# A change to a kernel

A Trainium2 kernel in raw Bass. Each change is traced through the code before it is run; then its result is given, and at the end why.

## The inputs

From the reference program:

~~~python
kernel_name = 'mk_prb_d2_jaxref_r8_0c3c84'
~~~

The reference program's inputs, by name, type and shape:

~~~text
L0_attn_x: float32 [8, 512, 128]
L0_attn_Q: float32 [64, 128, 16]
L0_attn_K: float32 [64, 128, 16]
L0_attn_V: float32 [64, 128, 16]
L0_attn_W: float32 [128, 64, 16]
L0_ffn_router_weight: float32 [32, 128]
L0_ffn_e_score_bias: float32 [32]
L0_ffn_gate_up_proj: float32 [32, 128, 128]
L0_ffn_down_proj: float32 [32, 128, 64]
L0_ffn_shared_gate_w: float32 [128, 128]
L0_ffn_shared_up_w: float32 [128, 128]
L0_ffn_shared_down_w: float32 [128, 128]
L1_attn_norm_w: float32 [128]
L1_attn_Wq: float32 [128, 128]
L1_attn_Wk: float32 [128, 64]
L1_attn_Wv: float32 [128, 64]
L1_attn_Wo: float32 [128, 128]
L1_attn_gate: float32 []
L1_attn_log_temperature: float32 []
L1_ffn_qweights: int32 [6, 128, 128]
L1_ffn_scales: float32 [6, 128, 8]
L1_ffn_biases: float32 [6, 128]
L1_ffn_lora_a: float32 [6, 32, 128]
L1_ffn_lora_b: float32 [6, 128, 32]
L1_ffn_ln_gamma: float32 [3, 128]
L1_ffn_ln_beta: float32 [3, 128]
~~~

## The kernel

This version passes the check below. Parts that the changes do not touch are left out, as marked.

~~~python
from contextlib import ExitStack
import concourse.bass as bass
from concourse import mybir
F32 = mybir.dt.float32
F32R = mybir.dt.float32r
BF16 = mybir.dt.bfloat16
I32 = mybir.dt.int32
U32 = mybir.dt.uint32
ACT = mybir.ActivationFunctionType
ALU = mybir.AluOpType
AX = mybir.AxisListType.X
P = 128
B, T, D = 8, 512, 128
TILES = T // P
H0, DQ = 16, 64
PAIRS = H0 // 2
E, I, TOPK = 32, 64, 6
UNITS = 1 + E // 2
# ... lines 19 to 24 stand in the diff
EPS_L2 = 1e-12
NORM_MIN = 1e-12
NEG = -1e30
GONE = -3e38
TAKEN = 3e38
SCALE0 = (DQ / D) / DQ
OUT0 = 1.0 / H0
G = 4
ROUNDS0 = B * PAIRS
# ... lines 34 to 41 left out
VHALVES = H0 * DQ // 512
FILLS = TILES * VHALVES
# ... lines 44 to 47 left out
HALF = 1280
# ... lines 49 to 55 left out
        self.eng, self.sem, self.base, self.n = eng, sem, base, 0
    def step(self, ins):
        ins.then_inc(self.sem, 1)
        self.n += 1
        self.eng.wait_ge(self.sem, self.base + self.n)
        return self
def build(nc, a, out_dram):
    with ExitStack() as ctx:
        def sb(name, shape, dt=F32):
            return ctx.enter_context(nc.sbuf_tensor(name, shape, dt))
        def sem(name):
            return ctx.enter_context(nc.semaphore(name))
        x_all = sb("x_all", [P, B, TILES, D])
        v_all = sb("v_all", [P, TILES, H0 * DQ])
        with ExitStack() as first:
            wqkv_hi = first.enter_context(nc.sbuf_tensor("wqkv_hi", [P, 3, PAIRS, P], F32R))
            with ExitStack() as raw:
                wqkv_raw = raw.enter_context(nc.sbuf_tensor("wqkv_raw", [P, 3, PAIRS, P], F32))
# ... lines 74 to 79 stand in the diff
        down_hi = sb("down_hi", [P, UNITS, D], F32R)
        w_out0 = sb("w_out0", [P, PAIRS, D])
        with ExitStack() as raw:
# ... lines 83 to 85 left out
        ebias = sb("ebias", [P, E])
        wqkv1 = sb("wqkv1", [P, QKV1])
        norm_w = sb("norm_w", [P, 1])
# ... lines 89 to 95 stand in the diff
        ln_g = sb("ln_g", [P, BLOCKS])
        ln_b = sb("ln_b", [P, BLOCKS])
        ident = sb("ident", [P, P])
# ... lines 99 to 114 left out
            hm_third = units.enter_context(nc.sbuf_tensor("hm_third", [P, 2, T], F32R))
        probs = sb("probs", [P, 2 * HALF])
        xn = probs[:, 2 * T:3 * T].rearrange("p (t d) -> p t d", d=D)
        sg_third = probs[:, 3 * T:4 * T]
# ... lines 119 to 133 left out
        spread = crow[:, 0, :].rearrange("p (t d) -> p t d", d=D)
# ... lines 135 to 141 left out
        with ExitStack() as first:
            gu_hi = first.enter_context(nc.sbuf_tensor("gu_hi", [P, UNITS, 2 * P], F32R))
            with ExitStack() as raw:
                gu_raw = raw.enter_context(nc.sbuf_tensor("gu_raw", [P, UNITS, 2 * P], F32))
            gu_lo = first.enter_context(nc.sbuf_tensor("gu_lo", [P, UNITS, 2 * P], F32R))
        room0 = sb("room0", [P, UNITS * 2 * P])
        room1 = sb("room1", [P, UNITS * 2 * P])
        mv_b = mv[:, :, :].rearrange("p (b t) s -> p b t s", t=TILES)
        rstd_b = rstd[:, :].rearrange("p (b t) -> p b t", t=TILES)
        flat_pt = pt[:, :, :, :, :].rearrange("p h j t q -> p (h j t q)")
        flat_yt = yt[:, :, :].rearrange("p n t -> p (n t)")
        flat_crow = crow[:, :, :].rearrange("p n t -> p (n t)")
        flat_rrow = rrow[:, :, :].rearrange("p n t -> p (n t)")
        qw = flat_crow[:, 0:NLIN * D].rearrange("p (n d) -> p n d", n=NLIN).bitcast(I32)
# ... lines 156 to 163 stand in the diff
        xn1 = [rows(room[g][:, 0:T]) for g in range(G)]
        ht = [room[g][:, T:2 * T] for g in range(G)]
        gt = [room[g][:, 2 * T:3 * T] for g in range(G)]
# ... lines 167 to 172 left out
        psum = ctx.enter_context(nc.psum_tensor("psum", [P, 8, 512], F32))
        bank = [psum[:, i, :] for i in range(8)]
# ... lines 175 to 209 left out
        def copied1(n):
            return ROUNDS0 + n - n // G
# ... lines 212 to 216 left out
        lora_loaded = sem("lora_loaded")
# ... lines 218 to 226 left out
        rw_hi_ready = sem("rw_hi_ready")
        rw_lo_ready = sem("rw_lo_ready")
        gu_hi_ready = sem("gu_hi_ready")
# ... lines 230 to 236 stand in the diff
        rstd_ready = sem("rstd_ready")
        row_ready = sem("row_ready")
        tr_done = sem("tr_done")
# ... lines 240 to 253 left out
        v_done = sem("v_done")
        v_taken = sem("v_taken")
# ... lines 256 to 271 left out
        rinv0_copied = sem("rinv0_copied")
        rinv0_stored = sem("rinv0_stored")
        rrow0_loaded = [sem(f"rrow0_loaded{i}") for i in range(RROWS)]
        y_divided = sem("y_divided")
        y_done = sem("y_done")
        y_ready = sem("y_ready")
# ... lines 278 to 280 left out
        hm_ready = sem("hm_ready")
# ... lines 282 to 286 left out
        down_done = sem("down_done")
# ... lines 288 to 325 left out
        def turned_rows1(k):
            return pt1 if k % 2 else pt
# ... lines 328 to 335 left out
        def low_wait(eng, n):
            b, u = n // UNITS, n % UNITS
            if u in POOL_LO:
# ... lines 339 to 345 stand in the diff
        WQKV_PIECES = [(slice(0, 2), slice(0, 1)), (slice(2, 3), slice(0, PAIRS)), (slice(0, 2), slice(1, 2)), (slice(0, 2), slice(2, PAIRS))]
        late_loads = [
            (down_raw[:, :, :], a["down"]), (w_out0[:, :, :], a["w_out0"]),
            (wqkv1[:, :], a["wqkv1"]), (norm_w[:, :], a["norm_w"]), (wo1[:, :], a["wo1"]),
            (gate1[:, :], a["gate1"].partition_broadcast(P)), (temp1[:, 0:1], a["temp1"].partition_broadcast(P)),
# ... lines 351 to 357 stand in the diff
        @block.sync
        def _(sp):
            def load_x(b):
                sp.dma_start(x_all[:, b, :, :], x_v[b, :, :, :]).then_inc(x_loaded[b], 16)
            wqkv_v = a["wqkv"].rearrange("p (a b n) -> p a b n", a=3, n=P)
            load_x(0)
            for i, (ab, pairs) in enumerate(WQKV_PIECES):
                sp.dma_start(wqkv_raw[:, ab, pairs, :], wqkv_v[:, ab, pairs, :]).then_inc(wqkv_loaded[i], 16)
                if i == 1:
                    sp.dma_start(rw_raw, a["router"]).then_inc(router_loaded, 16)
            sp.dma_start(ebias[:, :], a["ebias"].partition_broadcast(P)).then_inc(ebias_loaded, 16)
            sp.dma_start(gu_raw[:, :, :], a["gu"]).then_inc(gu_loaded, 16)
            for dst, src in late_loads:
                sp.dma_start(dst, src).then_inc(w_loaded, 16)
            for b in range(1, B):
                load_x(b)
            def store_weights(b):
                sp.wait_ge(combt_ready, b + 1)
                sp.dma_start(weights[b, :, :].rearrange("e (t q) -> (e t) q", q=P), combt).then_inc(combt_stored, 16)
                sp.wait_ge(combt_stored, 16 * (b + 1))
            def spread_weights(b, u):
                m = b * (UNITS - 1) + u - 1
                if m >= CROWS:
                    sp.wait_ge(hm_ready, m - CROWS + 1)
                for h in range(2):
                    sp.dma_start(crow[h * I:(h + 1) * I, m % CROWS, :],
                                 weights[b, 2 * (u - 1) + h, :].partition_broadcast(I)).then_inc(crow_loaded[m % CROWS], 16)
            def store_sums(b):
                sp.wait_ge(rinv0_copied, b + 1)
                sp.dma_start(sums[b, :, :, :].rearrange("p h (t q) -> (p h t) q", q=P), rinv0_rows).then_inc(rinv0_stored, 16)
            def spread_sums0(b, p):
                n = b * PAIRS + p
                if n >= RROWS:
                    sp.wait_ge(y_divided, n - RROWS + 1)
                for h in range(2):
                    sp.dma_start(rrow[h * DQ:(h + 1) * DQ, n % RROWS, :], sums[b, p, h, :].partition_broadcast(DQ)).then_inc(rrow0_loaded[n % RROWS], 16)
            for b in range(B):
# ... lines 395 to 399 left out
                sp.wait_ge(rinv0_stored, 16 * (b + 1))
                for u in range(2, UNITS):
                    if u + CROWS < UNITS:
# ... lines 403 to 419 stand in the diff
            for half in range(2):
                t = slice(*LAST_TILES[half])
                sp.wait_ge(rows_ready, B + half)
                sp.dma_start(out_v[B - 1, :, t, :], x_all[:, B - 1, t, :]).then_inc(stored, 16)
            sp.wait_ge(stored, 16 * (B + 1))
        @block.gpsimd
        def _(pool):
            setup = Chain(pool, pool_setup, 0)
            pool.memset(mhalf[:, :], -0.5).then_inc(pool_setup, 1)
            setup.n += 1
            setup.step(pool.memset(ident[:, :], 0.0))
            pool.affine_select(out=ident[:, :], in_=ident[:, :], compare_op=ALU.not_equal, fill=1.0, base=0,
                               pattern=[[-1, P]], channel_multiplier=1).then_inc(ident_ready, 1)
            def inv_sqrt0(b):
                s = slice(b * TILES, (b + 1) * TILES)
                pool.wait_ge(var_ready, b + 2)
                pool.tensor_tensor(rstd[:, s], var[:, s], mhalf[:, s], ALU.pow).then_inc(rstd_ready, 1)
            def causal_pieces(later, hide, k):
                for h in range(P // k):
                    rows_h = slice(h * k, (h + 1) * k)
                    setup.step(pool.affine_select(out=later[rows_h, :, :], in_=later[rows_h, :, :], compare_op=ALU.is_ge, fill=1.0,
                                                  base=0, pattern=[[-k, P // k], [1, P]], channel_multiplier=-1))
                    setup.step(pool.affine_select(out=hide[rows_h, :], in_=hide[rows_h, :], compare_op=ALU.not_equal, fill=NEG,
                                                  base=0, pattern=[[-1, k]], channel_multiplier=1))
            setup.step(pool.memset(later0[:, :, :], 0.0))
            setup.step(pool.memset(hide0[:, :], 0.0))
# ... lines 446 to 451 left out
            def spread_sums1(n):
                pool.wait_ge(rinv_ready, ROUNDS0 + 2 * n + 2)
# ... lines 454 to 458 left out
            def divide_pair(b, p):
                n = b * PAIRS + p
                pool.wait_ge(rrow0_loaded[n % RROWS], 32 * (n // RROWS + 1))
                pool.wait_ge(y_ready, n + 1)
                pool.tensor_tensor(yt[:, p, :], yt[:, p, :], rrow[:, n % RROWS, :], ALU.mult).then_inc(y_divided, 1)
            def low_part(b, u):
                pool.wait_ge(hi_ready, b * UNITS + u + 1)
# ... lines 466 to 479 left out
            def second_layer_ones():
                setup.step(pool.memset(bias_on[:, :], 0.0))
                for part in range(3):
                    setup.step(pool.memset(bias_on[32 * part:32 * part + 1, :], 1.0))
            def bias_part(part):
                pool.wait_ge(w1_loaded, W1_LOADS)
                rest = slice(32 * part, 32 * part + 32) if part else slice(0, P)
                for k in range(part):
                    if k:
                        setup.step(pool.tensor_copy(bias_bf[rest, :, :], bias_raw[rest, :, :]))
                    setup.step(pool.tensor_tensor(bias_raw[rest, :, :], bias_raw[rest, :, :], bias_bf[rest, :, :], ALU.subtract))
                setup.step(pool.tensor_copy(bias_bf[rest, :, :], bias_raw[rest, :, :]))
            def second_layer_weights():
                for part in range(3):
# ... lines 494 to 502 stand in the diff
                setup.step(pool.tensor_tensor(rstd[:, s], var[:, s], mhalf[:, s], ALU.pow))
                pool.tensor_tensor(nmr[:, s], nmean[:, s], rstd[:, s], ALU.mult)
                setup.step(pool.tensor_tensor(rsmall[:, 1, s], rstd[:, s], rstd[:, s], ALU.mult))
                setup.step(pool.tensor_tensor(rsmall[:, 1, s], rsmall[:, 1, s], mv[:, s, 1], ALU.mult))
                setup.step(pool.tensor_scalar(rsmall[:, 1, s], rsmall[:, 1, s], EPS_RMS, None, ALU.add))
                pool.tensor_tensor(rsmall[:, 0, s], rsmall[:, 1, s], mhalf[:, s], ALU.pow).then_inc(x1_rstd_ready, 1)
# ... lines 509 to 517 left out
            for k in range(len(DOWN_PIECES)):
                split_down(k)
            for b in range(B):
# ... lines 521 to 530 stand in the diff
                    s = slice((n0 + g) * TILES, (n0 + g + 1) * TILES)
                    pool.wait_ge(var1_ready, (q * BLOCKS + k) * G + g + 1)
                    setup.step(pool.tensor_tensor(rstd[:, s], var[:, s], mhalf[:, s], ALU.pow))
                    pool.tensor_tensor(nmr[:, s], nmean[:, s], rstd[:, s], ALU.mult).then_inc(nmr_ready, 1)
                def add_rows1(g):
                    pool.wait_ge(tr1_done[g], q + 1)
                    pool.tensor_tensor(xn1[g], xn1[g], x_all[:, n0 + g, :, :], ALU.add).then_inc(xr_ready[g], 1)
                def inv_norms(g, half):
                    c = slice(half * TILES // 2 * (H1 + KV1), (half + 1) * TILES // 2 * (H1 + KV1))
                    pool.wait_ge(ss1_ready, n0 + g + 1)
                    pool.tensor_tensor(rn1[:, g, c], ss1[:, g, c], mhalf[:, 0:TILES // 2 * (H1 + KV1)], ALU.pow).then_inc(rn1_ready, 1)
                def norm_qk(g):
                    pool.wait_ge(rn1_ready, 2 * (n0 + g) + 2)
                    rn = rn1[:, g, :].rearrange("p (t h) -> p t h", t=TILES)
                    setup.step(pool.tensor_tensor(rn[:, :, 0:H1], rn[:, :, 0:H1], temp1[:, 1:2].unsqueeze(1).to_broadcast([P, TILES, H1]), ALU.mult))
                    qv = qkv1[g][:, :, 0:H1 * HD1].rearrange("p t (h d) -> p t h d", d=HD1)
                    kv = qkv1[g][:, :, H1 * HD1:QK].rearrange("p t (h d) -> p t h d", d=HD1)
                    pool.tensor_tensor(qv, qv, rn[:, :, 0:H1].unsqueeze(3).to_broadcast([P, TILES, H1, HD1]), ALU.mult)
                    kn_v = kn1[g].rearrange("p t (h r d) -> p t h r d", r=H1 // KV1, d=HD1)
                    for r in range(H1 // KV1):
                        last = pool.tensor_tensor(kn_v[:, :, :, r, :], kv,
                                                  rn[:, :, H1:H1 + KV1].unsqueeze(3).to_broadcast([P, TILES, KV1, HD1]), ALU.mult)
# ... lines 553 to 589 left out
                for g in range(G):
# ... lines 591 to 593 left out
                    if g < G - 1:
                        pool.wait_ge(rrow_ready, n0 + g + 1)
                        pool.wait_ge(y_ready, copied1(n0 + g + 1))
                        pool.tensor_tensor(y1t[g], y1t[g], rrow[:, 0, :], ALU.mult).then_inc(y_divided, 1)
        @block.scalar
        def _(act):
# ... lines 600 to 603 left out
            def high_wqkv(i):
                ab, pairs = WQKV_PIECES[i]
                act.wait_ge(wqkv_loaded[i], 16)
                act.activation(wqkv_hi[:, ab, pairs, :], wqkv_raw[:, ab, pairs, :], ACT.Copy).then_inc(wqkv_hi_ready, 1)
            high_wqkv(0)
            for half in range(2):
                c = slice(half * T // 2, (half + 1) * T // 2)
                act.wait_ge(tr_done, half + 1)
                act.activation(xt_hi[:, 0, c], bank[4 + half][:, 0:T // 2], ACT.Copy).then_inc(xt_hi_ready, 1)
            act.wait_ge(router_loaded, 16)
            act.activation(rw_hi, rw_raw, ACT.Copy).then_inc(rw_hi_ready, 1)
            high_wqkv(1)
            high_wqkv(2)
            def split_gu(k):
                u = GU_PIECES[k]
                act.wait_ge(gu_loaded, 16)
                act.activation(gu_hi[:, u, :], gu_raw[:, u, :], ACT.Copy).then_inc(gu_hi_ready, 1)
            def second_layer_weights():
# ... lines 622 to 630 stand in the diff
            def copy_xt(b):
                act.wait_ge(tr_done, b + 2)
                act.activation(xt_hi[:, b % 2, :], bank[4], ACT.Copy).then_inc(xt_hi_ready, 1)
            def exps(rnd, c):
                act.wait_ge(max_ready, max_count(rnd, c))
                for t in CHUNKS[c]:
                    for h in range(2):
                        w, o, s = P * (t + 1), SCORE_COL[t], slice(h * TILES + t, h * TILES + t + 1)
                        last = act.activation(probs[:, h * HALF + PROB[t]:h * HALF + PROB[t] + w], bank[score_bank(rnd, c) + h][:, o:o + w],
                                              ACT.Exp, bias=mneg[:, s], accum_out=rsum[:, rnd % 2, s])
                last.then_inc(exp_done, 1)
            def next_exps(rnd, h):
# ... lines 643 to 645 left out
                o, s = h * HALF + PROB[t], slice(h * TILES + t, h * TILES + t + 1)
                last = act.activation(probs[:, o:o + T], bank[score_bank(rnd, 0) + h], ACT.Exp, bias=mneg[:, s], accum_out=rsum[:, rnd % 2, s])
                if h:
                    last.then_inc(exp_done, 1)
            def take_values(b, fills):
                for f in fills:
                    t, half = f // VHALVES, f % VHALVES
                    act.wait_ge(v_done, b * FILLS + f + 1)
                    act.activation(v_all[:, t, half * 512:(half + 1) * 512], value_bank(b, f), ACT.Copy).then_inc(v_taken, 1)
            def round_q(n, scale):
                act.wait_ge(qk_done, n * 2 + 1)
                act.activation(qk_hi[:, n % 2, 0, :], qk_banks(n)[0], ACT.Copy, scale=scale).then_inc(qk_hi_ready, 1)
            def round_k(n):
                act.wait_ge(qk_done, n * 2 + 2)
                act.activation(qk_hi[:, n % 2, 1, :], qk_banks(n)[1], ACT.Copy).then_inc(qk_hi_ready, 1)
            def take_tile1(rnd):
                act.wait_ge(turned, turn_count(rnd, 4))
                act.activation(pt[:, :, 0:2, 1, :], turn_bank(rnd, 4).rearrange("p (h j q) -> p h j q", h=2, q=P), ACT.Copy).then_inc(pt4_ready, 1)
            def exps1(k, c, h):
# ... lines 665 to 667 left out
                if c == 0 and k >= 2:
                    act.wait_ge(rinv_ready, ROUNDS0 + k - 1)
# ... lines 670 to 674 left out
            def take_tile1_1(k):
                act.wait_ge(turned1[4], k + 1)
                act.activation(turned_rows1(k)[:, :, 0:2, 1, :], turn_bank1(k, 4).rearrange("p (h j q) -> p h j q", h=2, q=P), ACT.Copy).then_inc(pt1_ready[4], 1)
            def take_turned1(k, s):
                act.wait_ge(turned1[s], k + 1)
                act.activation(turned_rows1(k)[:, s % 2, :, 3 - s // 2, :], turn_bank1(k, s).rearrange("p (j q) -> p j q", q=P), ACT.Copy).then_inc(pt1_ready[s], 1)
            def take_sums1(n):
                act.wait_ge(sums_turned, n + 1)
                act.wait_ge(y_divided, ROUNDS0 + n)
                act.activation(rrow[:, 0, :], SUMS, ACT.Copy).then_inc(rrow_ready, 1)
            def take_sums0(b):
                act.wait_ge(rinv0_turned, b + 1)
                act.activation(rinv0_rows, SUMS[0:PAIRS * 2 * TILES, 0:P], ACT.Copy).then_inc(rinv0_copied, 1)
            def copy_y(n):
                act.wait_ge(y_done, n + 1)
                act.activation(yt[:, n % PAIRS, :], bank[6], ACT.Copy).then_inc(y_ready, 1)
            def high_part(n, u):
                if u:
                    act.wait_ge(hm_ready, n // UNITS * (UNITS - 1) + u)
# ... lines 694 to 697 left out
                act.activation(hm_hi[u % 3], sg[u % 3], ACT.Copy).then_inc(hi_ready, 1)
            def copy_acc(b):
                act.wait_ge(acc_done, b + 1)
                act.activation(acc_cols, ACC, ACT.Copy).then_inc(acc_copied, 1)
# ... lines 702 to 706 left out
            def copy_combt(b):
                act.wait_ge(combt_done, b + 1)
                act.activation(combt, WEIGHTS_BANK[:, 0:P], ACT.Copy).then_inc(combt_ready, 1)
            def first_layer(b):
                if b:
# ... lines 712 to 718 stand in the diff
                        round_q(n + 1, SCALE0)
                        round_k(n + 1)
                        exps(n, 0)
# ... lines 722 to 725 left out
                    elif b:
# ... lines 727 to 738 left out
                    if b == 0 and p >= PAIRS - len(DOWN_PIECES):
                        u = DOWN_PIECES[p - PAIRS + len(DOWN_PIECES)]
                        act.wait_ge(w_loaded, W_LOADS)
                        act.activation(down_hi[:, u, :], down_raw[:, u, :], ACT.Copy).then_inc(down_hi_ready, 1)
                    if b == 0 and p < len(GU_PIECES):
                        split_gu(p)
                    if b == 0 and p == len(GU_PIECES):
                        act.wait_ge(w_loaded, W_LOADS)
                        act.activation(w_out0[:, :, :], w_out0[:, :, :], ACT.Copy, scale=OUT0).then_inc(act_setup, 1)
                for u in range(UNITS):
                    silu(b * UNITS + u, u)
                    if u:
                        high_part(b * UNITS + u - 1, u - 1)
                    if b == B - 1:
                        if u in ROWS1_AFTER:
                            act.wait_ge(y_done, ROUNDS0)
# ... lines 755 to 760 left out
                    if b < B - 1:
                        if u == ROWS_AFTER:
                            copy_xt(b + 1)
                        if u == QK_AFTER:
                            round_q((b + 1) * PAIRS, SCALE0)
# ... lines 766 to 772 stand in the diff
                act.wait_ge(tr1_done[g], q + 1)
                act.activation(ht[g], bank[first + g], ACT.Copy).then_inc(ht_ready[g], 1)
            def norm_rows1(n0, g):
# ... lines 776 to 792 left out
            for q in range(GROUPS):
                n0 = q * G
                def take_qkv1(g):
                    act.wait_ge(qkv1_done, n0 + g + 1)
                    act.wait_ge(x1_rstd_ready, n0 + g + 1)
                    o = psum[:, 6:8, :].rearrange("p b n -> p (b n)")
# ... lines 799 to 853 left out
                def copy_y1(g):
                    act.wait_ge(y_done, ROUNDS0 + n0 + g + 1)
                    act.activation(y1t[g], bank[6], ACT.Copy).then_inc(y_ready, 1)
# ... lines 857 to 898 left out
                if q + 1 == GROUPS:
                    first, second = (slice(lo * P, hi * P) for lo, hi in LAST_TILES)
                    act.wait_ge(y_done, ROUNDS0 + B)
                    act.activation(y1t[G - 1][:, first], LAST_Y_BANKS[0][:, first], ACT.Copy).then_inc(y_ready, 1)
                    act.wait_ge(sums_turned, B)
                    act.wait_ge(y_divided, ROUNDS0 + B - 1)
                    act.activation(rrow[:, 0, second], LAST_SUMS_BANKS[1][:, second], ACT.Copy).then_inc(rrow_ready, 1)
# ... lines 906 to 910 left out
        def _(dve):
# ... lines 912 to 917 left out
            def variances0(b):
# ... lines 919 to 922 left out
                dve.tensor_scalar(var[:, s], mv[:, s, 1], EPS, None, ALU.add).then_inc(var_ready, 1)
# ... lines 924 to 946 left out
            def take_logits(b):
# ... lines 948 to 952 left out
                dve.tensor_tensor(rl[:, :, :], rl[:, :, :], lg[:, :, 0, :], ALU.add).then_inc(logits_taken, 1)
                dve.wait_ge(logits_taken, b + 1)
                chain.step(dve.tensor_reduce(sm, rl[:, :, :], AX, ALU.max, negate=True))
                dve.tensor_tensor(rl[:, :, :], rl[:, :, :], over_experts(sm), ALU.add).then_inc(rl_ready, 1)
# ... lines 957 to 981 left out
            def route_divide():
                chain.step(dve.reciprocal(ri, sm))
                dve.tensor_tensor(comb_et, comb[:, :, :], over_experts(ri), ALU.mult).then_inc(comb_ready, 1)
# ... lines 985 to 999 left out
            def rest_q(n, scale):
                dve.wait_ge(qk_hi_ready, n * 2 + 1)
                dve.scalar_tensor_tensor(qk_lo[:, n % 2, 0, :], qk_banks(n)[0], scale, qk_hi[:, n % 2, 0, :].bitcast(F32),
                                         ALU.mult, ALU.subtract).then_inc(qk_lo_ready, 1)
# ... lines 1004 to 1038 left out
            def first_variances(half):
# ... lines 1040 to 1043 left out
                dve.tensor_scalar(var[:, s], mv[:, s, 1], EPS, None, ALU.add).then_inc(var_ready, 1)
# ... lines 1045 to 1064 left out
            for f in range(4, FILLS):
                t, half = f // VHALVES, f % VHALVES
                dve.wait_ge(v_done, f + 1)
                dve.tensor_copy(v_all[:, t, half * 512:(half + 1) * 512], value_bank(0, f)).then_inc(v_taken, 1)
            def gate(n, u):
                dve.wait_ge(silu_done, n + 1)
                dve.tensor_tensor(sg[u % 3], sg[u % 3], UNIT_BANKS[u % 2][1], ALU.mult).then_inc(su_done, 1)
# ... lines 1072 to 1074 left out
            def hidden(b, u):
                m = b * (UNITS - 1) + u - 1
                dve.wait_ge(su_done, b * UNITS + u + 1)
                dve.wait_ge(crow_loaded[m % CROWS], 32 * (m // CROWS + 1))
                dve.tensor_tensor(sg[u % 3], sg[u % 3], crow[:, m % CROWS, :], ALU.mult).then_inc(hm_ready, 1)
            def add_rows(b):
# ... lines 1081 to 1086 stand in the diff
                    if p == 0 and b:
                        rest_q(n + 1, SCALE0)
                        rest_k(n + 1)
# ... lines 1090 to 1106 left out
                for u in range(UNITS):
                    if u == 0:
                        take_turned(n, [3])
                    gate(b * UNITS + u, u)
# ... lines 1111 to 1115 left out
                    if u and u - 1 not in POOL_LO:
                        low_part(b * UNITS + u - 1, u - 1)
# ... lines 1118 to 1121 left out
                        row_stats(b - 1, x_all[:, b - 1, :, :], x1_var_ready)
                    if b < B - 1:
                        if u == ROWS_AFTER:
# ... lines 1125 to 1130 stand in the diff
                for t in range(TILES):
                    last = dve.bn_stats(stats[:, b * TILES + t, :], src[:, t, :])
                chain.step(last)
# ... lines 1134 to 1136 left out
                dve.tensor_scalar(nmean[:, s], mv[:, s, 0], -1.0, None, ALU.mult)
                dve.tensor_scalar(var[:, s], mv[:, s, 1], EPS, None, ALU.add).then_inc(out_sem, 1)
            def norm_rows1(n0, g):
                dve.wait_ge(x1_rstd_ready, n0 + g + 1)
                for t in range(TILES):
                    k = (n0 + g) * TILES + t
                    last = dve.tensor_scalar(xn1[g][:, t, :], x_all[:, n0 + g, t, :], mv[:, k, 0:1], rstd[:, k:k + 1], ALU.subtract, ALU.mult)
# ... lines 1144 to 1152 left out
            for q in range(GROUPS):
# ... lines 1154 to 1160 left out
                def add_hidden(k, g):
                    dve.wait_ge(f_done, (q * (BLOCKS - 1) + k) * G + g + 1)
                    dve.scalar_tensor_tensor(ht[g], bank[g], bias_col[:, 2 * k + 1:2 * k + 2], ht[g], ALU.add, ALU.add).then_inc(h_ready, 1)
                def take_ffn(g):
# ... lines 1165 to 1167 left out
                    dve.tensor_tensor(x, x, ffn_bank(g), ALU.add).then_inc(ffn_ready, 1)
# ... lines 1169 to 1208 left out
                def add_attention(g, n0=n0):
                    dve.wait_ge(rows_done, n0 + g + 1)
                    dve.tensor_tensor(x_all[:, n0 + g, :, :].rearrange("p t d -> p (t d)"), rows1_bank(g), xn1[g].rearrange("p t d -> p (t d)"),
                                      ALU.add).then_inc(rows_ready, 1)
# ... lines 1213 to 1256 left out
                if q + 1 == GROUPS:
# ... lines 1258 to 1261 left out
                    dve.wait_ge(y_ready, copied1(B) + 1)
                    dve.tensor_tensor(y[:, cols[0]], y[:, cols[0]], LAST_SUMS_BANKS[0][:, cols[0]], ALU.mult).then_inc(y_divided, 1)
                    dve.wait_ge(y_done, ROUNDS0 + B + 1)
                    dve.wait_ge(rrow_ready, B)
                    dve.tensor_tensor(y[:, cols[1]], LAST_Y_BANKS[1][:, cols[1]], rrow[:, 0, cols[1]], ALU.mult).then_inc(y_divided, 1)
                    for half, c in enumerate(cols):
                        dve.wait_ge(rows_done, n0 + G + half)
                        dve.tensor_tensor(x[:, c], LAST_ROWS_BANKS[half][:, c], past[:, c], ALU.add).then_inc(rows_ready, 1)
# ... lines 1270 to 1277 left out
                dve.wait_ge(y_done, ROUNDS0 + n0 + G)
                dve.wait_ge(rrow_ready, n0 + G)
                dve.tensor_tensor(y1t[G - 1], bank[6], rrow[:, 0, :], ALU.mult).then_inc(y_divided, 1)
# ... lines 1281 to 1288 left out
        def _(pe):
            mm = nc.tensor.matmul
            K = dict(skip_group_check=True)
            def transpose_rows(dst, src):
                for t in range(TILES):
                    last = nc.tensor.transpose(dst[:, t * P:(t + 1) * P], src[:, t, :], ident[:, :])
                return last
            pe.wait_ge(ident_ready, 1)
            def keep_at_work(times):
                for _ in range(times):
                    mm(bank[0][:, 0:P], ident[:, :], ident[:, :], start=True, stop=True)
# ... lines 1300 to 1308 stand in the diff
                for i in which:
                    rb = qk_banks(n)[i]
                    split_matmul(nc, rb, (wqkv_hi[:, i, p, :], wqkv_lo[:, i, p, :]), (xt_hi[:, x, :], xt_lo[:, x, :]), True, True).then_inc(qk_done, 1)
            def project_values(b, fills):
                for f in fills:
                    t, half = f // VHALVES, f % VHALVES
                    if b == 0:
# ... lines 1316 to 1319 left out
                        if f in (4, 6, 7):
                            pe.wait_ge(v_taken, f - 1)
                    elif f >= 2:
                        pe.wait_ge(v_taken, b * FILLS + f - 1)
                    else:
                        pe.wait_ge(qk_lo_ready, b * PAIRS * 2 + f + 1)
                    c, n = slice(t * P, (t + 1) * P), PAIRS // VHALVES
                    w = [v[:, 2, half * n:(half + 1) * n, :].rearrange("p n m -> p (n m)") for v in (wqkv_hi, wqkv_lo)]
                    split_matmul(nc, value_bank(b, f), (xt_hi[:, b % 2, c], xt_lo[:, b % 2, c]), w, True, True).then_inc(v_done, 1)
            ROWS0 = [slice(0, DQ), slice(DQ, 2 * DQ)]
            def score_products(rnd, c, masked=False):
                hi, lo = qk_hi[:, rnd % 2, :, :], qk_lo[:, rnd % 2, :, :]
                for i, t in enumerate(CHUNKS[c]):
                    w, o = P * (t + 1), SCORE_COL[t]
                    qs_, ks = slice(t * P, (t + 1) * P), slice(0, w)
# ... lines 1335 to 1391 left out
            def weigh_values(Y, heads, m):
# ... lines 1393 to 1401 left out
                last.then_inc(y_done, 1)
# ... lines 1403 to 1416 left out
            def unit_down(b, u):
                low_wait(pe, b * UNITS + u)
# ... lines 1419 to 1425 left out
            def project_out(b, i):
                pe.wait_ge(y_divided, b * PAIRS + 2 * i + 2)
# ... lines 1428 to 1448 left out
            def router_logits(b):
                pe.wait_ge(xt_lo_ready, b + 2)
                if b:
                    pe.wait_ge(rinv0_copied, b)
# ... lines 1453 to 1466 left out
            def score_group(n):
# ... lines 1468 to 1479 left out
                if n == 0:
                    pe.wait_ge(v_taken, FILLS - 1)
# ... lines 1482 to 1492 left out
            def slot(n):
# ... lines 1494 to 1511 left out
                if p < PAIRS - 2:
                    if p:
                        pe.wait_ge(y_ready, n)
                    else:
                        pe.wait_ge(acc_copied, b) if b else pe.wait_ge(v_taken, FILLS)
# ... lines 1517 to 1519 left out
                else:
                    pe.wait_ge(y_ready, n)
# ... lines 1522 to 1527 left out
            def first_head(b):
                n = b * PAIRS
                project_out(b - 1, 0)
                unit_down(b - 1, UNITS - 3)
                project_out(b - 1, 1)
                unit_down(b - 1, UNITS - 2)
# ... lines 1534 to 1541 stand in the diff
                score_masks(n, 1, True)
                score_products(n, 0, True).then_inc(scored, 1)
                score_products(n, 1, True).then_inc(scored, 1)
                project_out(b - 1, 2)
            def units(b):
# ... lines 1547 to 1555 left out
                pe.wait_ge(y_ready, n)
                weigh_pair(n)
                turn_sums0(b)
                for u in range(2, UNITS):
                    project_unit(b, u)
                    if b < B - 1:
# ... lines 1562 to 1565 left out
                        if u == QK_AFTER:
                            pe.wait_ge(y_ready, n + 1)
                            pe.wait_ge(logits_taken, b + 2)
# ... lines 1569 to 1583 stand in the diff
            first_batch_rows()
            pe.wait_ge(xt_lo_ready, 2)
            pe.wait_ge(wqkv_lo_ready, 1)
# ... lines 1587 to 1595 left out
            pe.wait_ge(v_taken, 2)
# ... lines 1597 to 1599 left out
            pe.wait_ge(v_taken, 4)
            project_qk(1, range(2))
            project_values(0, range(4, FILLS))
# ... lines 1603 to 1623 left out
            pe.wait_ge(su_done, B * UNITS)
            pe.wait_ge(lin_ready, 1)
# ... lines 1626 to 1633 left out
            for q in range(GROUPS):
                n0 = q * G
                def turn_q(g):
                    pe.wait_ge(qkn_ready, n0 + g + 1)
                    transpose_rows(qk_banks(ROUNDS0 + n0 + g)[0], qkv1[g][:, :, 0:H1 * HD1]).then_inc(qk_done, 1)
                def turn_k(g):
                    transpose_rows(qk_banks(ROUNDS0 + n0 + g)[1], kn1[g]).then_inc(qk_done, 1)
# ... lines 1641 to 1655 left out
                def project_qkv(g):
# ... lines 1657 to 1661 left out
                    else:
                        pe.wait_ge(y_divided, ROUNDS0 + n0)
# ... lines 1664 to 1679 left out
                def lin_out(k, g):
                    pe.wait_ge(gt_ready, (q * BLOCKS + k) * G + g + 1)
                    mm(bank[g], lin[:, 2 * k + 1, :], gt[g], start=True, stop=True).then_inc(f_done, 1)
# ... lines 1683 to 1737 left out
                def output_rows(g, n0=n0):
                    pe.wait_ge(rrow_ready, n0 + g + 1)
                    pe.wait_ge(y_divided, ROUNDS0 + n0 + g + 1)
# ... lines 1741 to 1744 left out
                def last_rows(half):
                    pe.wait_ge(y_divided, ROUNDS0 + B + half)
# ... lines 1747 to 1751 left out
                def finish(k):
# ... lines 1753 to 1768 left out
                    weigh_tile(0, 2, range(3)).then_inc(y_done, 1)
# ... lines 1770 to 1776 left out
                    weigh_tile(1, 1, range(2)).then_inc(y_done, 1)
# ... lines 1778 to 1783 left out
                pe.wait_ge(qk_lo_ready, (ROUNDS0 + n0) * 2 + 2)
# ... lines 1785 to 1802 left out
                def first_pair(k):
# ... lines 1804 to 1810 left out
                    pe.wait_ge(qk_lo_ready, (ROUNDS0 + n0 + 1) * 2 + 1)
# ... lines 1812 to 1821 left out
                def even_pair(k, g):
# ... lines 1823 to 1833 left out
                    if g + 1 < G:
                        pe.wait_ge(qk_lo_ready, (ROUNDS0 + n0 + g + 1) * 2 + 1)
# ... lines 1836 to 1838 left out
                    if g + 1 < G:
                        pe.wait_ge(qk_lo_ready, (ROUNDS0 + n0 + g + 1) * 2 + 2)
# ... lines 1841 to 1849 left out
                def odd_pair(k, g):
# ... lines 1851 to 1857 left out
                    if g + 1 < G:
                        pe.wait_ge(qk_lo_ready, (ROUNDS0 + n0 + g + 1) * 2 + 2)
# ... lines 1860 to 1874 left out
                    else:
# ... lines 1876 to 1878 left out
                        pe.wait_ge(qk_lo_ready, (ROUNDS0 + n0 + 1) * 2 + 2)
# ... lines 1880 to 1884 left out
                    if g:
                        pe.wait_ge(y_ready, copied1(n0 + g - 1))
# ... lines 1887 to 1977 left out
~~~

## The check

Each version is built for the chip and then run in the instruction-level simulator with its race detector on. The run must end, and the outputs must be finite and agree with the reference within bounds. A version can fail by a data race, a semaphore race, a deadlock, NaN or inf, wrong values, a read of memory that it has not written, or a refusal by the build. The simulator fills memory that was never written with NaN and refuses most reads of bytes that still belong to an earlier tile.

## Change 1, to the kernel above

~~~diff
--- before.py
+++ after.py
@@ -19,6 +19,7 @@
 H1, KV1, HD1 = 4, 2, 32
 QKV1 = (H1 + 2 * KV1) * HD1
 R, GROUP, NLIN = 32, 16, 6
+LORA_TILES = 3
 BLOCKS = NLIN // 2
 EPS = 1e-5
 EPS_RMS = 1e-6
@@ -74,6 +75,7 @@
             wqkv_lo = first.enter_context(nc.sbuf_tensor("wqkv_lo", [P, 3, PAIRS, P], F32R))
         pt1 = sb("pt1", [P, 2, TILES, TILES, P])
         wqkv_rest = sb("wqkv_rest", [P, 2 * 3 * PAIRS * P - 2 * TILES * TILES * P])
+        lin = wqkv_rest[:, PAIRS * P:PAIRS * P + NLIN * D].rearrange("p (i o) -> p i o", o=D)
         with ExitStack() as raw:
             down_raw = raw.enter_context(nc.sbuf_tensor("down_raw", [P, UNITS, D], F32))
         down_lo = sb("down_lo", [P, UNITS, D], F32R)
@@ -89,7 +91,6 @@
         wo1 = sb("wo1", [P, D])
         gate1 = sb("gate1", [P, 1])
         temp1 = sb("temp1", [P, 2])
-        lin = sb("lin", [P, NLIN, D])
         bias_col = sb("bias_col", [P, NLIN])
         bias_bf = sb("bias_bf", [P, NLIN, D], BF16)
         bias_on = sb("bias_on", [P, P], BF16)
@@ -156,8 +157,7 @@
         qs = flat_crow[:, NLIN * D:2 * NLIN * D].rearrange("p (n d) -> p n d", n=NLIN)
         wf = flat_crow[:, 0:NLIN * D].rearrange("p (n d) -> p n d", n=NLIN)
         bias_raw = flat_rrow[:, 0:NLIN * D].rearrange("p (n d) -> p n d", n=NLIN)
-        la, lb = (flat_pt[0:R, k * NLIN * D:(k + 1) * NLIN * D].rearrange("p (n d) -> p n d", n=NLIN) for k in (0, 1))
-        lora = lin[:, :, :].rearrange("p i o -> p (i o)")
+        la, lb = (probs[0:LORA_TILES * R, k * 2 * D:(k + 1) * 2 * D].rearrange("p (j d) -> p j d", d=D) for k in (0, 1))
         room = [v_all[:, :, :].rearrange("p t n -> p (t n)"), room0[:, :], room1[:, :], flat_yt]
         def rows(v):
             return v.rearrange("p (t n) -> p t n", t=TILES)
@@ -230,7 +230,7 @@
         gu_lo_ready = sem("gu_lo_ready")
         act_setup = sem("act_setup")
         lora_done = sem("lora_done")
-        lora_taken = sem("lora_taken")
+        wf_ready = sem("wf_ready")
         lin_ready = sem("lin_ready")
         dve_chain = sem("dve_chain")
         var_ready = sem("var_ready")
@@ -339,7 +339,7 @@
                 eng.wait_ge(pool_lo_ready, b * len(POOL_LO) + sum(v <= u for v in POOL_LO))
             else:
                 eng.wait_ge(lo_ready, b * (UNITS - len(POOL_LO)) + u + 1 - sum(v <= u for v in POOL_LO))
-        LORA_AFTER = 16
+        LORA_AFTER, W1_AFTER = 6, 16
         WARM, WARM_BETWEEN = 9, 3
         GU_PIECES = [slice(0, 5), slice(5, 9), slice(9, 13), slice(13, UNITS)]
         DOWN_PIECES = [slice(0, 5), slice(5, 9), slice(9, 13), slice(13, UNITS)]
@@ -351,7 +351,8 @@
             (bias_col[:, :], a["bias_col"]), (ln_g[:, :], a["ln_g"]), (ln_b[:, :], a["ln_b"]),
         ]
         W_LOADS = 16 * len(late_loads)
-        lora_loads = [(la, a["la"]), (lb, a["lb"])]
+        lora_loads = [(v[r * R:(r + 1) * R, :, :], a[n].rearrange("r (j k) d -> k r j d", k=LORA_TILES)[r, :, :, :])
+                      for v, n in ((la, "la"), (lb, "lb")) for r in range(LORA_TILES)]
         w1_loads = [(qw, a["qw"]), (bias_raw, a["bias_row"].partition_broadcast(P))]
         w1_loads += [(qs[g * GROUP:(g + 1) * GROUP, :, :], a["qs"][g, :, :].partition_broadcast(GROUP)) for g in range(D // GROUP)]
         W1_LOADS = 16 * len(w1_loads)
@@ -403,17 +404,16 @@
                         spread_weights(b, u + CROWS)
                     if u in SUMS_AFTER:
                         spread_sums0(b, SUMS_AFTER.index(u))
-                    if b == 0:
-                        sp.wait_ge(y_done, PAIRS)
-                        if u == 2:
-                            for dst, src in lora_loads:
-                                sp.dma_start(dst, src).then_inc(lora_loaded, 16)
-                if b == 0:
-                    sp.wait_ge(hm_ready, UNITS - 1)
-                    sp.wait_ge(y_divided, PAIRS)
+                    if b == B - 1 and u == 2:
+                        sp.wait_ge(y_done, ROUNDS0)
+                        for dst, src in lora_loads:
+                            sp.dma_start(dst, src).then_inc(lora_loaded, 16)
+                if b == B - 2:
+                    sp.wait_ge(hm_ready, (B - 1) * (UNITS - 1))
+                    sp.wait_ge(y_divided, (B - 1) * PAIRS)
                     for dst, src in w1_loads:
                         sp.dma_start(dst, src).then_inc(w1_loaded, 16)
-                    sp.wait_ge(lin_ready, 1)
+                    sp.wait_ge(wf_ready, 1)
             for b in range(B - 1):
                 sp.wait_ge(rows_ready, b + 1)
                 sp.dma_start(out_v[b, :, :, :], x_all[:, b, :, :]).then_inc(stored, 16)
@@ -494,9 +494,8 @@
                     bias_part(part)
                 setup.step(pool.tensor_copy(wf, qw))
                 setup.step(pool.tensor_scalar(wf, wf, 1.0 / 7.5, -1.0, ALU.mult, ALU.add))
-                setup.step(pool.tensor_tensor(wf, wf, qs, ALU.mult))
-                pool.wait_ge(lora_taken, 2)
-                pool.tensor_tensor(lin[:, :, :], lin[:, :, :], wf, ALU.add).then_inc(lin_ready, 1)
+                pool.wait_ge(v_done, B * FILLS)
+                pool.tensor_tensor(lin, wf, qs, ALU.mult).then_inc(wf_ready, 1)
             def inv_sqrt1(b):
                 s = slice(b * TILES, (b + 1) * TILES)
                 pool.wait_ge(x1_var_ready, b + 1)
@@ -521,10 +520,10 @@
                 if b < B - 1:
                     inv_sqrt0(b + 1)
                 units(b)
-                if b == 0:
+                if 0 < b < B - 1:
+                    inv_sqrt1(b - 1)
+                if b == B - 2:
                     second_layer_weights()
-                elif b < B - 1:
-                    inv_sqrt1(b - 1)
             for q in range(GROUPS):
                 n0 = q * G
                 def inv_sqrt(k, g):
@@ -622,9 +621,6 @@
                 act.wait_ge(w_loaded, W_LOADS)
                 act.activation(wqkv1[:, :], wqkv1[:, :], ACT.Copy, scale=norm_w[:, 0:1])
                 act.activation(wo1[:, :], wo1[:, :], ACT.Copy, scale=gate1[:, 0:1]).then_inc(act_setup, 1)
-                act.wait_ge(lora_done, 1)
-                act.activation(lora[:, 0:512], bank[4], ACT.Copy).then_inc(lora_taken, 1)
-                act.activation(lora[:, 512:NLIN * D], bank[5][:, 0:NLIN * D - 512], ACT.Copy).then_inc(lora_taken, 1)
             def router_exps(b):
                 act.wait_ge(rl_ready, b + 1)
                 act.activation(rexp[:, :, :], rl[:, :, :], ACT.Exp).then_inc(rexp_done, 1)
@@ -712,7 +708,6 @@
                     router_exps(b)
                 if b == 1:
                     act.activation(temp1[:, 1:2], temp1[:, 0:1], ACT.Exp).then_inc(act_setup, 1)
-                    act.wait_ge(lora_taken, 2)
                 for p in range(PAIRS):
                     n = b * PAIRS + p
                     if p == 0 and b:
@@ -766,7 +761,7 @@
                             round_k((b + 1) * PAIRS)
                         if V_AFTER <= u < V_AFTER + FILLS // 2:
                             take_values(b + 1, range(2 * (u - V_AFTER), 2 * (u - V_AFTER) + 2))
-                        if b == 0 and u == LORA_AFTER:
+                        if b == 0 and u == W1_AFTER:
                             second_layer_weights()
                 high_part(b * UNITS + UNITS - 1, UNITS - 1)
             def take_ht(q, g, first=0):
@@ -1081,6 +1076,12 @@
                 dve.wait_ge(acc_turned, b + 1)
                 x = x_all[:, b, :, :].rearrange("p t d -> p (t d)")
                 dve.tensor_tensor(x, x, rows_bank(b), ALU.add).then_inc(x1_ready, 1)
+            def add_lora():
+                dve.wait_ge(wf_ready, 1)
+                dve.wait_ge(lora_done, 1)
+                tiles = lin.rearrange("p (j k) d -> p k j d", k=LORA_TILES)
+                products = psum[:, 4:4 + LORA_TILES, 0:2 * D].rearrange("p k (j d) -> p k j d", d=D)
+                dve.tensor_tensor(tiles, tiles, products, ALU.add).then_inc(lin_ready, 1)
             def first_layer(b):
                 for p in range(PAIRS):
                     n = b * PAIRS + p
@@ -1125,6 +1126,8 @@
                             split_xt(b + 1)
                         if u == LOGITS_AFTER:
                             take_logits(b + 1)
+                    elif u == LORA_AFTER:
+                        add_lora()
                 low_part(b * UNITS + UNITS - 1, UNITS - 1)
             def row_stats(b, src, out_sem):
                 s = slice(b * TILES, (b + 1) * TILES)
@@ -1300,9 +1303,12 @@
             keep_at_work(WARM)
             def add_lora():
                 pe.wait_ge(lora_loaded, 16 * len(lora_loads))
-                o = psum[:, 4:6, :].rearrange("p b n -> p (b n)")
-                for i in range(NLIN):
-                    last = mm(o[:, i * D:(i + 1) * D], la[:, i, :], lb[:, i, :], start=True, stop=True)
+                pe.wait_ge(rinv0_copied, B)
+                pe.wait_ge(y_ready, ROUNDS0)
+                for j in range(NLIN // LORA_TILES):
+                    for i in range(LORA_TILES):
+                        r = slice(i * R, (i + 1) * R)
+                        last = mm(bank[4 + i][:, j * D:(j + 1) * D], la[r, j, :], lb[r, j, :], start=True, stop=True)
                 last.then_inc(lora_done, 1)
             def project_qk(n, which):
                 x, p = n // PAIRS % 2, n % PAIRS
@@ -1534,8 +1540,6 @@
                 unit_down(b - 1, UNITS - 1)
                 pe.wait_ge(qk_lo_ready, n * 2 + 2)
                 pe.wait_ge(v_taken, (b + 1) * FILLS)
-                if b == 1:
-                    pe.wait_ge(lora_taken, 2)
                 project_qk(n + 1, range(2))
                 pe.wait_ge(su_done, b * UNITS)
                 score_masks(n, 0, True)
@@ -1569,15 +1573,12 @@
                             project_qk((b + 1) * PAIRS, range(2))
                         if V_AFTER <= u < V_AFTER + FILLS // 2:
                             project_values(b + 1, range(2 * (u - V_AFTER), 2 * (u - V_AFTER) + 2))
-                        if b == 0 and u == LORA_AFTER:
-                            pe.wait_ge(v_taken, 2 * FILLS)
-                            add_lora()
+                    elif u == LORA_AFTER:
+                        add_lora()
                     elif u in TURN1_AFTER:
                         g = TURN1_AFTER.index(u)
-                        if g == 1:
-                            pe.wait_ge(rinv0_copied, B)
-                        if g == 2:
-                            pe.wait_ge(y_ready, ROUNDS0)
+                        if g == 0:
+                            pe.wait_ge(lin_ready, 1)
                         turn_rows(0, g, 4)
                     if u >= 3:
                         unit_down(b, u - 3)
~~~

### Trace

1. Hunks in order.
   - Constant `LORA_TILES = 3` is added.
   - `lin` leaves its own tensor for `wqkv_rest` columns 1024..1791.
   - `la`, `lb` move from `flat_pt` to `probs[0:96, 0:256]` and `[0:96, 256:512]`; `lora` goes.
   - `lora_taken` becomes `wf_ready`.
   - `LORA_AFTER` becomes 6; `W1_AFTER` is 16.
   - `lora_loads` becomes six DMAs.
   - SP loads LoRA data at b=7, u=2, and the packed weights after b=6.
   - Pool multiplies into `lin` after `v_done`; its call moves to b=6.
   - ACT loses the LoRA copies and a wait.
   - DVE gains `add_lora`, on banks 4..6.
   - PE `add_lora` uses row groups and banks 4..6, moves to b=7, and loses a wait in `first_head`; the `TURN1_AFTER` waits change.

2. Where does `lin` lie? `wqkv_hi` holds 3·8·128 = 3072 words and `wqkv_lo` another 3072 behind it, in the space `wqkv_raw` left. `pt1` covers words 0..4095 and `wqkv_rest` 4096..6143 (6144−4096 = 2048 words). `lin` covers 5120..5887, which is words 2048..2815 of `wqkv_lo`: third index a=2, pairs 0..5. Those are the low value weights. The query and key weights, a=0 and 1, end at word 2047, so `project_qk` in batch 7 is not touched. The slice ends at 1792 of 2048.

3. Can Pool overwrite value weights still to be read? The readers are `project_values`, each ending in `.then_inc(v_done, 1)`. FILLS is 4·2 = 8. Batch 7's fills are issued in `units(6)` through `project_values(b + 1, ...)`, bringing the count to 64. Pool has `pool.wait_ge(v_done, B * FILLS)`, that is 64, directly before `pool.tensor_tensor(lin, wf, qs, ALU.mult)`. The Trainium skill states that matmuls complete in program order, so 64 covers every earlier read. The overlap is ordered.

4. Can that wait hang? Pool reaches it after `inv_sqrt0(7)`, `units(6)` and `inv_sqrt1(5)`. The fills of batch 7 need ACT's `take_values` in batch 6 and nothing from this Pool routine. SP first waits for `hm_ready` 7·16 = 112 and `y_divided` 56, both batch-6 counts. It then loads and waits for `wf_ready` 1 before batch 7. Pool needs only those loads and `v_done`, so no cycle appears here. `inv_sqrt1` still runs for b = 1..6, giving arguments 0..5, as before.

5. Do the packed loads overwrite live rows? `qw`, `wf`, `qs` lie in `crow`, and `bias_raw` lies in `rrow`. Count 112 covers every `hidden` of batches 0..6; count 56 covers every `divide_pair` of those batches. Batch 7's rows are spread by SP only after `wf_ready`. The `wf` steps and `bias_part` steps are chained, and the final multiply carries `wf_ready` itself, so its reads of `wf` and `qs` are complete. Later reuse is ordered.

6. Is `probs` free at the LoRA loads? SP does `sp.wait_ge(y_done, ROUNDS0)`, 64. The exponentials of round 63 precede its transposes and its value products on PE, whose last product posts 64. The printed aliases `xn` and `sg_third` start at columns 1024 and 1536, clear of 0..511. Aliases on omitted lines cannot be checked. Later `exps1` writes follow second-layer PE work, itself after the LoRA products.

7. Do the six loads match the products? For group r, the source `"r (j k) d -> k r j d"` at index r is [32, 2, 128], and the destination `v[r * R:(r + 1) * R, :, :]` has the same shape. Three groups for each of two tensors give six increments of 16; PE waits for 96. Partitions 0..95 are all filled, so no operand is unwritten. Matrix n is j·3+k: n=0 sits in group 0, j=0; n=4 in group 1, j=1; n=5 in group 2, j=1.

8. Do row groups collide in PSUM? Starts 0, 32 and 64 are three row tiles. The skill warns that different row tiles must not write one bank at once. Here `bank[4 + i]` binds tile i to its own bank: (j=0,i=0) bank 4 columns 0..127, (0,1) bank 5, (1,2) bank 6 columns 128..255. The second `start=True` clears bits and not data, and nothing accumulates. The last product's increment stands for all six, since matmuls complete in order.

9. Are banks 4..6 free at u=6 of batch 7? The former waits `rinv0_copied` B and `y_ready` 64, which guarded `turn_rows` for g=1 and g=2, now precede the LoRA products, covering banks 5 and 6. Bank 4's `copy_xt(7)` belongs to batch 6, and round 63's turned tiles are consumed before its value product, issued before the u loop. The next printed writer is `turn_rows(0, g, 4)`; g=0 now waits `lin_ready`, after DVE's read. The values of `TURN1_AFTER` are left out; a first value under 6 would stall PE before its own LoRA work, and nothing printed suggests it.

10. Is there a cycle in batch 7? PE at u=6 needs SP's loads. SP at u=2 may first wait `hm_ready` 112+2 = 114, i.e. `hidden(7, 2)`. PE has already projected units up to 6 by then. DVE blocks only at its own u=6, after `gate` for unit 6. DVE needs `wf_ready`, already required before SP could enter batch 7. The places of `take_sums0` and the last `copy_y` in ACT's unit loop are omitted; the rest is acyclic.

11. Is DVE's add legal and aligned? `tiles` is [128, 3, 2, 128], `products` likewise, both fp32. One input comes from PSUM, the other from SBUF, as the skill allows. Element (k, j) of `tiles` is matrix j·3+k, the order of step 7. Pool's earlier write is ordered by `wf_ready`. The sum is scaled weight plus LoRA product, the same terms as before.

12. Removed waits. ACT and PE waits on `lora_taken` protected banks and `lin` copies in batch 1; that use is gone, and every printed wait on the name is removed. `act_setup` increments keep their number. PE's later `lin_ready` wait still holds, and through `wf_ready` it also orders `bias_bf`.

13. Weighing: no printed line gives a fault. The riskiest new access is Pool's write of `lin` over the low value weights, closed by `pool.wait_ge(v_done, B * FILLS)`. Residual doubt rests on omitted constants and aliases. The forecast is a pass.

Verdict before the run: it passes the check (chance of passing: 80 in 100).

### Result

The version failed with a data race.

~~~text
RaceCondition: Single-core race (core 0)
WRITE(probs) without proper synchronization with prior op READ(hm_third) which is PE instruction #6124, but this WRITE is only synchronized with PE instructions through #6097. The current op is SDMA packets on HWDGE queue of SP (qSPDynamicHW) engines 0,1,2,3,4,5,6,7,8,9,10,11,12,13,14,15 (#399 on engine 0).
Prior Instruction I-15650 :  PE Matmult out=[dt.float32@psum_set+3584:[[4096, 128], [1, 512]]] in=[dt.float32r@hm_third_set:[[1024, 128], [1, 512]], dt.float32r@down_lo_set+256:[[2176, 128], [1, 128]]] start_tensor_calc=False stop_tensor_calc=False tile_size=(128, 128) tile_position=(0, 0)  update:S[down_done]++1
Current Instruction I-655 :  SP DMACopy wait:S[y_done]>=64 out=[dt.float32@probs_set:[[2560, 32], [128, 2], [1, 128]]] in=[dt.float32@in_la_set:[[384, 64], [1, 1], [1, 128]]] queue=qSPDynamicHW mode=Copy oob_is_err=True cce_op=AluOpType.bypass single_packet=False ant_dge_precooked=False  update:S[lora_loaded]+=16
~~~

## Trying a fix

The message sets the `la` DMA, waiting for `y_done` 64, against a PE read of `hm_third`. The read takes `down_lo` at +256 = 2·128, unit 2, into psum +3584, bank 7. PE is covered only through #6097, while the read is #6124, so it is likely `unit_down(7, 2)`, issued at u=5. `probs` therefore shares bytes with `hm_third`, whose 1024 columns likely lie before `xn` at 1024. Unit 2, and by `u % 3` units 5, 8, 11 and 14, still use it. Round 63 frees `probs` from exponentials, not from units. The changed `la, lb` line, covering both tensors, set this off. Their bytes must stay unused from `y_done` 64 until the products at u=6. The former home `flat_pt` does that; another wait would not keep the units out, and columns 2048..2559 may have left-out aliases.

~~~diff
--- before.py
+++ after.py
@@ -158,5 +158,5 @@
         wf = flat_crow[:, 0:NLIN * D].rearrange("p (n d) -> p n d", n=NLIN)
         bias_raw = flat_rrow[:, 0:NLIN * D].rearrange("p (n d) -> p n d", n=NLIN)
-        la, lb = (probs[0:LORA_TILES * R, k * 2 * D:(k + 1) * 2 * D].rearrange("p (j d) -> p j d", d=D) for k in (0, 1))
+        la, lb = (flat_pt[0:LORA_TILES * R, k * 2 * D:(k + 1) * 2 * D].rearrange("p (j d) -> p j d", d=D) for k in (0, 1))
         room = [v_all[:, :, :].rearrange("p t n -> p (t n)"), room0[:, :], room1[:, :], flat_yt]
         def rows(v):
~~~

Round 63's value products are the last first-layer readers of `pt`, and `y_done` 64 follows them, as count 8 did in the passing version. Columns 0..511 on partitions 0..95 fit, and later `pt` writes likely depend on PE work after the LoRA products. Hidden aliases, a first `TURN1_AFTER` below 6, or a bank use masked by the first message could still fail, but the known-free home makes a pass likely. Chance of passing: 84 in 100.

The patched version passed the check.

The pass bears out that moving `la` and `lb` off `probs` removes the race. It cures the fault and adds no wait. The three row groups, the new time and the new home of `lin` stay; the placement in `probs` is given up. "Known-free home" was shown for batch 0 only. That `pt` has no other use between `y_done` 64 and the products at u=6 of batch 7 rested on left-out lines; the simulator bore it out, and no chip ran it.

## Why change 1 failed

The rule that decides the case comes from the message: two accesses to the same bytes, at least one of them a write, need an order between them, under whichever names the tensors go. A count that ends one use of shared bytes does not cover another use of them that need not be complete when the count is reached.

Before the change `la` and `lb` lay in `flat_pt`, loaded in batch 0 after `sp.wait_ge(y_done, PAIRS)`. The waits for `lora_taken` 2 held batch 1 back until the products had been copied out.

A chip could be harmed too: the load may land before PE reads unit 2's values. Likely also, ACT's `high_part` for unit 5 could overwrite `la` before the LoRA products (not run).

The trace in hindsight. Step 6 went wrong. It asked "Is `probs` free at the LoRA loads?" and checked only the exponentials and the named views. It assumed that memory shared with `probs` appears only as a view of `probs`, and put the rest down to omitted lines.

The printed line `hm_third = units.enter_context(nc.sbuf_tensor("hm_third", [P, 2, T], F32R))`, directly above `probs = sb("probs", [P, 2 * HALF])` and indented further, points to the reuse. It is the stack idiom that step 2 had worked out for `wqkv_raw`. `xn` begins at column 2·T, which would be just past the words of `hm_third` if both tensors start at the same address; the lines that fix the start of `hm_third` are left out, and the message shows only that the bytes overlap.

Step 13's "no printed line gives a fault" falls with it. Steps 3 and 4, on the overwriting of value weights and the wait for them, hold. The patched version leaves both as they were.

To carry over. When a change places data in a buffer allocated after a closed allocation stack, list the tensors of that stack that share its bytes. Every access through them to the bytes of the new data that comes before the new data must be complete before the write, and every later write through them to those bytes must come after the last read of the new data, not only the accesses that use the buffer's own name.
